# A change to a kernel

A Trainium2 kernel in Tile for eight cores. Each change is traced through the code before it is run; then its result is given, and at the end why.

## The inputs

From the reference program:

~~~python
kernel_name = 'mk_decoder_postln_d1_seqx_r4_9b294b'
~~~

The reference program's inputs, by name, type and shape, before any split over the cores:

~~~text
x: bfloat16 [4, 512, 256]
ctx_1024: bfloat16 [4, 512, 256]
mask_Bx1x1xS2_ff0: bfloat16 [4, 1, 1, 512]
L0_attn_Wq: bfloat16 [256, 256]
L0_attn_bq: bfloat16 [256]
L0_attn_Wk: bfloat16 [256, 256]
L0_attn_bk: bfloat16 [256]
L0_attn_Wv: bfloat16 [256, 256]
L0_attn_bv: bfloat16 [256]
L0_attn_Wg: bfloat16 [256, 1]
L0_attn_bg: bfloat16 [1]
L0_xattn_Wq: bfloat16 [256, 256]
L0_xattn_bq: bfloat16 [256]
L0_xattn_Wk: bfloat16 [256, 256]
L0_xattn_bk: bfloat16 [256]
L0_xattn_Wv: bfloat16 [256, 256]
L0_xattn_bv: bfloat16 [256]
L0_xattn_Wo: bfloat16 [256, 256]
L0_xattn_bo: bfloat16 [256]
L0_ffn_clip_x: bfloat16 [1]
L0_ffn_clip_down: bfloat16 [1]
L0_ffn_w_gate: bfloat16 [704, 256]
L0_ffn_w_up: bfloat16 [704, 256]
L0_ffn_w_down: bfloat16 [256, 704]
~~~

## The kernel

This version passes the check below. Lines that stand in the diff are not repeated here, as marked.

~~~python
import numpy as np
import ml_dtypes
import concourse.bass as bass
# ... lines 4 to 9 stand in the diff
OP = mybir.AluOpType
AX = mybir.AxisListType
# ... lines 12 to 22 stand in the diff
    return {
        "x": (("core_a", "core_b"), None, None),
        "ctx_1024": (("core_a", "core_b"), None, None),
        "mask_Bx1x1xS2_ff0": (("core_a", "core_b"), None, None, None),
        "L0_ffn_w_gate": (allax, None),
        "L0_ffn_w_up": (allax, None),
        "L0_ffn_w_down": (allax, None),
    }
def kernel(tc, ins, outs):
    nc = tc.nc
    out_flat = outs[0].flatten_outer_dims() if hasattr(outs[0], "flatten_outer_dims") else outs[0][:, :, :].flatten_outer_dims()
# ... lines 34 to 48 stand in the diff
        gath_d = ct([128, 8, 6, 32], BF, "gath_d")
# ... lines 50 to 92 stand in the diff
        nc.sync.dma_start(out=wu_g[:], in_=ins["L0_ffn_w_up"][:, :])
        wd_g = ct([32, FF], BF, "wdown_raw")
        nc.sync.dma_start(out=wd_g[:], in_=ins["L0_ffn_w_down"][:, :])
        nc.gpsimd.dma_start(out=bcol[:, 1:2], in_=ins["L0_ffn_clip_x"][:].unsqueeze(0).broadcast_to([128, 1]))
# ... lines 97 to 140 stand in the diff
            for t in range(4):
                p = ps.tile([128, 2, 128], BF, name=name + "_ps", tag="m")
                for k in range(2):
                    nc.tensor.transpose(p[:, k, :], src[:, t, k * 128 : (k + 1) * 128], identb[:])
                eng = engs[t % len(engs)]
                if eng is nc.scalar:
# ... lines 147 to 333 stand in the diff
            )
            p = ps.tile([128, 2, 128], BF, name="cT_ps", tag="m")
            for k in range(2):
                nc.tensor.transpose(p[:, k, :], cn[:, k * 128 : (k + 1) * 128], identb[:])
            cT = wp.tile([128, 2, 128], BF, name="cT")
            nc.vector.tensor_copy(out=cT[:], in_=p[:])
            p = psm("wo_ps")
            for k in range(2):
# ... lines 342 to 374 stand in the diff
            scl = wp.tile([npart, 1], F32, name=name + "_s")
            nc.vector.tensor_scalar(out=scl[:], in0=am[:], scalar1=1.0 / 127.0, scalar2=None, op0=OP.mult)
            inv = wp.tile([npart, 1], F32, name=name + "_i")
            nc.vector.reciprocal(inv[:], scl[:])
            t1 = wp.tile([npart, ncol], F32, name=name + "_t")
            nc.vector.tensor_scalar(out=t1[:], in0=raw[:], scalar1=inv[:], scalar2=127.0, op0=OP.mult, op1=OP.min)
            nc.vector.tensor_scalar(out=t1[:], in0=t1[:], scalar1=-128.0, scalar2=MAGIC, op0=OP.max, op1=OP.add)
            q = wp.tile([npart, ncol], BF, name=name + "_q")
            nc.vector.tensor_scalar(out=q[:], in0=t1[:], scalar1=MAGIC, scalar2=scl[:], op0=OP.subtract, op1=OP.mult)
            return q
        gsend = ct([128, 4, FR], BF, "gsend")
        dsend = ct([128, 6, 32], BF, "dsend")
        nc.gpsimd.memset(dsend[:], 0.0)
        gq = quant_w(wg_g, FR, D, "qg")
        uq = quant_w(wu_g, FR, D, "qu")
        dq = quant_w(wd_g, 32, FF, "qd")
        p = ps.tile([128, 4, FR], BF, name="wT_ps", tag="m")
        for n, q in enumerate((gq, uq)):
            for k in range(2):
                nc.tensor.transpose(p[:, 2 * n + k, :], q[:, k * 128 : (k + 1) * 128], identb[0:FR, 0:FR])
        nc.vector.tensor_copy(out=gsend[:], in_=p[:])
        p = ps.tile([128, 6, 32], BF, name="dT_ps", tag="m")
        for t in range(6):
            w = 128 if t < 5 else 64
            nc.tensor.transpose(p[0:w, t, :], dq[:, 128 * t : 128 * t + w], identb[0:32, 0:32])
        nc.vector.tensor_copy(out=dsend[:, 0:5, :], in_=p[:, 0:5, :])
        nc.vector.tensor_copy(out=dsend[0:64, 5, :], in_=p[0:64, 5, :])
        with tc.collective(replica_groups=GROUPS, shared_outs=[gath_gu[:], gath_d[:]], sems=2, stream="w") as cc:
            s0, s1 = cc.sems
            inc = cc.remote_dma_broadcast_einops(gath_gu[:], gsend[:], remote_sem=s0, repeat="R p a c -> S p a R c")
            inc1 = cc.remote_dma_broadcast_einops(gath_d[:], dsend[:], remote_sem=s1, repeat="R p a c -> S p R a c")
# ... lines 406 to 417 stand in the diff
            nc.vector.tensor_reduce(out=m[:], in_=mxcols, axis=AX.X, op=OP.max)
            p = ps.tile([1, 128], F32, name="gm_ps", tag="m")
            nc.tensor.transpose(p[:], m[:], identf[:])
            ms = ct([1, 1], F32, "gm_s" + str(which))
            nc.vector.tensor_reduce(out=ms[:], in_=p[:], axis=AX.X, op=OP.max)
            with tc.collective(replica_groups=GROUPS, shared_outs=[dst[:]], sems=1, stream=stream) as cc:
                (sem,) = cc.sems
                inc = cc.remote_dma_broadcast_einops(dst[:], ms[:], remote_sem=sem, repeat="R p f -> S p (R f)")
                cc.wait_inc(sem, inc, acquire=[dst[:]])
            p = ps.tile([128, 8], F32, name="gb_ps", tag="m")
            nc.tensor.matmul(p[:], lhsT=ones_row[:], rhs=dst[:], start=True, stop=True)
            gm = wp.tile([128, 1], F32, name="gm_g")
            nc.vector.tensor_reduce(out=gm[:], in_=p[:], axis=AX.X, op=OP.max)
            scl = ct([128, 1], F32, "gscl" + str(which))
            nc.vector.tensor_tensor(out=scl[:], in0=gm[:], in1=cl[:, which : which + 1], op=OP.mult)
            inv = ct([128, 1], F32, "ginv" + str(which))
            nc.vector.reciprocal(inv[:], scl[:])
            return scl, inv
        sx, ix = global_max(mx1[:], mx_all1, "m1", 0)
        nc.scalar.preload_act_table_set("silu_and_others")
        xt = ct([128, 2 * NQ], F32, "xq_t")
        xqT = ct([128, 2, NQ], BF, "xqT")
        nc.vector.tensor_scalar(out=xt[:], in0=x2T[:].rearrange("p k q -> p (k q)"), scalar1=ix[:], scalar2=127.0, op0=OP.mult, op1=OP.min)
        nc.vector.tensor_scalar(out=xt[:], in0=xt[:], scalar1=-128.0, scalar2=MAGIC, op0=OP.max, op1=OP.add)
        nc.vector.tensor_scalar(out=xqT[:].rearrange("p k q -> p (k q)"), in0=xt[:], scalar1=MAGIC, scalar2=None, op0=OP.subtract)
        hT = ct([128, 6, NQ], F32, "hT")
        mx2 = ct([128, 4], F32, "mx2")
        nc.vector.memset(mx2[:], 0.0)
        for uu in range(3):
            pg = ps.tile([128, 2, 2, NQ], F32, name="ffn_ps", tag="s")
            for n in range(2):
                for tt in range(2):
                    t = 2 * uu + tt
                    w = 128 if t < 5 else 64
                    for k in range(2):
                        nc.tensor.matmul(
                            pg[0:w, n, tt, :], lhsT=gath_gu[:, 2 * n + k, :, :].rearrange("p r c -> p (r c)")[:, 128 * t : 128 * t + w], rhs=xqT[:, k, :], start=(k == 0), stop=(k == 1)
                        )
            sil = wp.tile([128, 2, NQ], F32, name="sil")
            parts = [(128, slice(0, 2))] if uu < 2 else [(128, slice(0, 1)), (64, slice(1, 2))]
            for i, (np_, sl) in enumerate(parts):
                nc.scalar.activation(out=sil[0:np_, sl, :], in_=pg[0:np_, 0, sl, :], func=ACT.Silu, scale=sx[0:np_, :])
                hs = hT[0:np_, 2 * uu + sl.start : 2 * uu + sl.stop, :]
                nc.vector.scalar_tensor_tensor(
                    out=hs.rearrange("p a q -> p (a q)"), in0=pg[0:np_, 1, sl, :].rearrange("p a q -> p (a q)"), scalar=sx[0:np_, :],
                    in1=sil[0:np_, sl, :].rearrange("p a q -> p (a q)"), op0=OP.mult, op1=OP.mult,
                )
                nc.vector.tensor_reduce(out=mx2[0:np_, uu + i : uu + i + 1], in_=hs, axis=AX.XY, op=OP.max, apply_absolute_value=True)
        sh, ihv = global_max(mx2[:], mx_all2, "m2", 1)
        hq = ct([128, 6, NQ], BF, "hq")
        for uu in range(3):
            parts = [(128, 2 * uu, 2 * uu + 2)] if uu < 2 else [(128, 4, 5), (64, 5, 6)]
            for np_, lo, hi in parts:
                hv = hT[0:np_, lo:hi, :].rearrange("p a q -> p (a q)")
                nc.vector.tensor_scalar(out=hv, in0=hv, scalar1=ihv[0:np_, :], scalar2=127.0, op0=OP.mult, op1=OP.min)
                nc.vector.tensor_scalar(out=hv, in0=hv, scalar1=-128.0, scalar2=MAGIC, op0=OP.max, op1=OP.add)
                nc.vector.tensor_scalar(out=hq[0:np_, lo:hi, :].rearrange("p a q -> p (a q)"), in0=hv, scalar1=MAGIC, scalar2=None, op0=OP.subtract)
        yb = ct([128, 2, D], BF, "yb")
        for t in range(2):
            p = psm("dn_ps")
            for it in range(6):
                np_ = 128 if it < 5 else 64
                nc.tensor.matmul(
                    p[:, 0:D], lhsT=hq[0:np_, it, t * 128 : (t + 1) * 128], rhs=gath_d[0:np_, :, it, :],
                    start=(it == 0), stop=(it == 5),
# ... lines 483 to 489 stand in the diff
                cc.wait_inc(sem, inc, acquire=[fin[:, t, :, :]])
            eng = nc.sync if t == 0 else nc.scalar
            eng.dma_start(out=out_flat.rearrange("(r t p) d -> t p r d", t=2, p=128)[t], in_=fin[:, t, :, :])
~~~

## The check

Each version is built for the chip and then run in the instruction-level simulator with its race detector on. The run must end, and the outputs must be finite and agree with the reference within bounds. A version can fail by a data race, a semaphore race, a deadlock, NaN or inf, wrong values, a read of memory that it has not written, or a refusal by the build. The simulator fills memory that was never written with NaN and refuses most reads of bytes that still belong to an earlier tile. Tile gives a tile its slot at its first write; tiles of one tag take their slots in the order in which the code first writes them, while other ready work may be reordered; a deadlock over slots is found when the kernel is built.

## Change 1, to the kernel above

~~~diff
--- before.py
+++ after.py
@@ -4,6 +4,7 @@
 import concourse.tile as tile
 from concourse import mybir
 F32 = mybir.dt.float32
+F16 = mybir.dt.float16
 BF = mybir.dt.bfloat16
 I32 = mybir.dt.int32
 ACT = mybir.ActivationFunctionType
@@ -12,11 +13,11 @@
 S = 512
 D = 256
 H = 16
-DH = 16
 NQ = 256
 FF = 704
 FR = 88
 MAGIC = 12582912.0
+LN510 = float(np.log(510.0))
 GROUPS = [list(range(8))]
 def input_shard_spec():
     allax = ("core_a", "core_b", "hbm")
@@ -34,15 +35,21 @@
     ident_np = np.eye(128, dtype=np.float32)
     identb_d = nc.inline_tensor(ident_np.astype(ml_dtypes.bfloat16), name="ident_bf")
     identf_d = nc.inline_tensor(ident_np, name="ident_f32")
-    sgn_np = np.stack([np.full((128, 1), -256.0, np.float32), np.full((128, 1), 256.0, np.float32)])
-    sgn_d = nc.inline_tensor(sgn_np, name="half_shift")
+    par = (np.arange(128) // 16) % 2
+    cst_d = nc.inline_tensor(np.stack([1.0 - par, par, np.full(128, 1e-5), np.zeros(128)], 1).astype(np.float32), name="cst")
+    dist = np.zeros((2, 128, 4, NQ), np.float32)
+    for hf in range(2):
+        j = np.arange(128)[:, None, None] + 128 * np.arange(4)[None, :, None]
+        i = np.arange(NQ)[None, None, :] + hf * NQ
+        dist[hf] = 2.0 - np.abs(i - j)
+    dist_d = nc.inline_tensor(dist.reshape(2, 128, 4 * NQ).astype(np.float16), name="dist")
     with (
         tc.sbuf_pool(name="const", bufs=1) as cp,
         tc.sbuf_pool(name="work", bufs=2) as wp,
-        tc.sbuf_pool(name="probs", bufs=4) as pp,
+        tc.sbuf_pool(name="probs", bufs=8) as pp,
         tc.psum_pool(name="ps", bufs=2) as ps,
     ):
-        nc.scalar.preload_act_table_set("exp_and_others")
+        nc.scalar.preload_act_table_set("natural_log_exp_and_others")
         def ct(shape, dt, name):
             return cp.tile(shape, dt, name=name)
         gath_gu = ct([128, 4, 8, FR], BF, "gath_gu")
@@ -50,43 +57,46 @@
         mx_all1 = ct([1, 8], F32, "mx_all1")
         mx_all2 = ct([1, 8], F32, "mx_all2")
         fin = ct([128, 2, 8, 256], BF, "fin")
-        half = nc.sync.partition_id() % 2
-        own_off = half * 256
-        oth_off = (1 - half) * 256
-        x_d = ins["x"]
         xa = ct([128, 4, D], BF, "xa")
-        nc.sync.dma_start(out=xa[:, 0:2, :], in_=x_d[0, bass.ds(own_off, 256), :].rearrange("(t p) d -> p t d", p=128))
-        nc.sync.dma_start(out=xa[:, 2:4, :], in_=x_d[0, bass.ds(oth_off, 256), :].rearrange("(t p) d -> p t d", p=128))
+        nc.sync.dma_start(out=xa[:], in_=ins["x"][0].rearrange("(t p) d -> p t d", p=128))
         identb = ct([128, 128], BF, "identb")
         nc.scalar.dma_start(out=identb[:], in_=identb_d[:, :])
         def load_w(name, eng):
             t = ct([128, 2, D], BF, name + "_raw")
             eng.dma_start(out=t[:], in_=ins[name][:, :].rearrange("(k p) n -> p k n", p=128))
             return t
-        wk1 = load_w("L0_attn_Wk", nc.scalar)
+        wk1 = load_w("L0_attn_Wk", nc.sync)
         wq1 = load_w("L0_attn_Wq", nc.scalar)
-        wg = ct([128, 2, 1], BF, "wg")
-        nc.gpsimd.dma_start(out=wg[:], in_=ins["L0_attn_Wg"][:, :].rearrange("(k p) n -> p k n", p=128))
-        brow = ct([1, 4, D], BF, "brow")
-        for n, nm in enumerate(["L0_attn_bq", "L0_attn_bk", "L0_xattn_bq", "L0_xattn_bk"]):
-            nc.gpsimd.dma_start(out=brow[:, n, :], in_=ins[nm][:].unsqueeze(0))
-        wv1 = load_w("L0_attn_Wv", nc.sync)
+        rows1 = ct([3, D], BF, "rows1")
+        nc.gpsimd.dma_start(out=rows1[0:1, :], in_=ins["L0_attn_bk"][:].unsqueeze(0))
+        nc.gpsimd.dma_start(out=rows1[1:2, :], in_=ins["L0_attn_bq"][:].unsqueeze(0))
+        nc.gpsimd.dma_start(out=rows1[2:3, :], in_=ins["L0_attn_Wg"][:, :].rearrange("p n -> n p"))
         bcol = ct([128, 4], BF, "bcol")
         nc.gpsimd.dma_start(out=bcol[:, 0:1], in_=ins["L0_attn_bg"][:].unsqueeze(0).broadcast_to([128, 1]))
-        sgn = ct([128, 1], F32, "sgn")
-        nc.sync.dma_start(out=sgn[:], in_=sgn_d[bass.ds(half, 1), :, :].rearrange("a p n -> (a p) n"))
+        cst = ct([128, 4], F32, "cst")
+        nc.sync.dma_start(out=cst[:], in_=cst_d[:, :])
+        wv1 = load_w("L0_attn_Wv", nc.scalar)
+        dsti = ct([128, 4, NQ], F16, "dsti")
+        half = nc.sync.partition_id() % 2
+        nc.sync.dma_start(out=dsti[:].rearrange("p k q -> p (k q)"), in_=dist_d[bass.ds(half, 1), :, :].rearrange("a p n -> (a p) n"))
         ca = ct([128, 4, D], BF, "ca")
         nc.sync.dma_start(out=ca[:], in_=ins["ctx_1024"][0].rearrange("(t p) d -> p t d", p=128))
-        wk2 = load_w("L0_xattn_Wk", nc.scalar)
+        wk2 = load_w("L0_xattn_Wk", nc.sync)
         wv2 = load_w("L0_xattn_Wv", nc.sync)
-        wq2 = load_w("L0_xattn_Wq", nc.scalar)
+        wq2 = load_w("L0_xattn_Wq", nc.sync)
         wo2 = load_w("L0_xattn_Wo", nc.sync)
         bv1b = ct([128, D], BF, "bv1b")
         nc.gpsimd.dma_start(out=bv1b[:], in_=ins["L0_attn_bv"][:].unsqueeze(0).broadcast_to([128, D]))
+        rows2 = ct([3, D], BF, "rows2")
+        nc.gpsimd.dma_start(out=rows2[0:1, :], in_=ins["L0_xattn_bk"][:].unsqueeze(0))
+        nc.gpsimd.dma_start(out=rows2[1:2, :], in_=ins["L0_xattn_bq"][:].unsqueeze(0))
+        nc.gpsimd.dma_start(out=rows2[2:3, :], in_=ins["L0_xattn_bv"][:].unsqueeze(0))
+        mrow = ct([128, 4], BF, "mrow")
+        nc.gpsimd.dma_start(
+            out=mrow[:], in_=ins["mask_Bx1x1xS2_ff0"][0, 0, 0, :].rearrange("(k p) -> p k", p=128), allow_slow_non_contiguous=True
+        )
         bob = ct([128, D], BF, "bob")
         nc.gpsimd.dma_start(out=bob[:], in_=ins["L0_xattn_bo"][:].unsqueeze(0).broadcast_to([128, D]))
-        bv2c = ct([128, 2], BF, "bv2c")
-        nc.gpsimd.dma_start(out=bv2c[:], in_=ins["L0_xattn_bv"][:].rearrange("(k p) -> p k", p=128), allow_slow_non_contiguous=True)
         wg_g = ct([FR, D], BF, "wgate_raw")
         nc.sync.dma_start(out=wg_g[:], in_=ins["L0_ffn_w_gate"][:, :])
         wu_g = ct([FR, D], BF, "wup_raw")
@@ -97,44 +107,14 @@
         nc.gpsimd.dma_start(out=bcol[:, 2:3], in_=ins["L0_ffn_clip_down"][:].unsqueeze(0).broadcast_to([128, 1]))
         identf = ct([128, 128], F32, "identf")
         nc.sync.dma_start(out=identf[:], in_=identf_d[:, :])
-        mrow = ct([128, 4], BF, "mrow")
-        nc.gpsimd.dma_start(
-            out=mrow[:], in_=ins["mask_Bx1x1xS2_ff0"][0, 0, 0, :].rearrange("(k p) -> p k", p=128), allow_slow_non_contiguous=True
-        )
-        wpad = {}
-        for nm in ("wk1", "wq1", "wk2", "wq2"):
-            wpad[nm] = ct([128, 2, H, 32], BF, nm + "_pad")
-            nc.gpsimd.memset(wpad[nm][:], 0.0)
-        bpad = ct([1, 4, H, 32], BF, "bpad")
-        nc.gpsimd.memset(bpad[:], 0.0)
-        one1 = ct([1, 1], BF, "one1")
-        nc.vector.memset(one1[:], 1.0)
+        even, odd, eps = cst[:, 0:1], cst[:, 1:2], cst[:, 2:3]
+        pe_off = (nc.tensor.partition_id() % 2) * NQ
+        pool_off = (nc.gpsimd.partition_id() % 2) * 2
         ones_row = ct([1, 128], F32, "ones_row")
         nc.vector.memset(ones_row[:], 1.0)
         v1 = ct([128, 4, H, 17], BF, "v1")
-        nc.gpsimd.memset(v1[:], 1.0)
+        nc.vector.memset(v1[:, :, :, 16], 1.0)
         v2 = ct([128, 4, H, 17], BF, "v2")
-        def pad_copy(eng, nm, raw):
-            eng.tensor_copy(
-                out=wpad[nm][:, :, :, 0:16].rearrange("p k h d -> p (k h) d"),
-                in_=raw[:].rearrange("p k (h d) -> p (k h) d", d=16),
-            )
-        pad_copy(nc.vector, "wk1", wk1)
-        pad_copy(nc.vector, "wq1", wq1)
-        nc.vector.tensor_copy(
-            out=bpad[:, :, :, 0:16].rearrange("p k h d -> p (k h) d"),
-            in_=brow[:].rearrange("p k (h d) -> p (k h) d", d=16),
-        )
-        wgb = ct([128, 2, 128], BF, "wgb")
-        nc.vector.tensor_copy(out=wgb[:], in_=wg[:].broadcast_to([128, 2, 128]))
-        b_half = ct([128, 1], F32, "b_half")
-        nc.vector.tensor_scalar(out=b_half[:], in0=bcol[:, 0:1], scalar1=0.5, scalar2=None, op0=OP.mult)
-        nij = ct([128, 4, NQ], F32, "nij")
-        for hf in range(2):
-            nc.gpsimd.iota(
-                nij[:, 2 * hf : 2 * hf + 2, :], pattern=[[-128, 2], [1, NQ]], base=0, channel_multiplier=-1,
-                allow_small_or_imprecise_dtypes=True,
-            )
         def psm(name):
             return ps.tile([128, 512], F32, name=name, tag="m")
         def transpose_tokens(src, dstT, name, engs):
@@ -147,187 +127,195 @@
                     nc.scalar.copy(out=dstT[:, :, t * 128 : (t + 1) * 128], in_=p[:])
                 else:
                     eng.tensor_copy(out=dstT[:, :, t * 128 : (t + 1) * 128], in_=p[:])
+        def bias_cols(rows, name):
+            p = ps.tile([128, 2, 3], F32, name=name + "_ps", tag="o")
+            for k in range(2):
+                nc.tensor.matmul(p[:, k, :], lhsT=rows[:, k * 128 : (k + 1) * 128], rhs=identb[0:3, 0:3], start=True, stop=True)
+            return p
+        def q_bias(bcols, col, name):
+            t = ct([128, 2, 2], F32, name)
+            nc.vector.tensor_scalar(out=t[:, 0, :], in0=bcols[:, :, col], scalar1=even, scalar2=None, op0=OP.mult)
+            nc.vector.tensor_scalar(out=t[:, 1, :], in0=bcols[:, :, col], scalar1=odd, scalar2=None, op0=OP.mult)
+            return t
+        def proj_K(dst, w, srcT, bcols, name, engs):
+            for g in range(2):
+                p = psm(name + "_ps")
+                for k in range(2):
+                    nc.tensor.matmul(p[:], lhsT=w[:, k, g * 128 : (g + 1) * 128], rhs=srcT[:, k, :], start=(k == 0), stop=(k == 1))
+                if engs[g] is nc.scalar:
+                    nc.scalar.activation(out=dst[:, g, :], in_=p[:], func=ACT.Identity, bias=bcols[:, g, 0:1], scale=1.0)
+                else:
+                    nc.vector.tensor_scalar(out=dst[:, g, :], in0=p[:], scalar1=bcols[:, g, 0:1], scalar2=None, op0=OP.add)
+        def proj_V(dst, w, srcT, name, engs, kscale=None):
+            for tp in range(2):
+                p = psm(name + "_ps")
+                for t in range(2):
+                    for k in range(2):
+                        nc.tensor.matmul(
+                            p[:, t * D : (t + 1) * D], lhsT=srcT[:, k, (2 * tp + t) * 128 : (2 * tp + t + 1) * 128], rhs=w[:, k, :], start=(k == 0), stop=(k == 1)
+                        )
+                if kscale is None:
+                    src = p[:].rearrange("p (a d) -> p a d", d=16)
+                    dd = dst[:, 2 * tp : 2 * tp + 2, :, 0:16].rearrange("p t h d -> p (t h) d")
+                    if engs[tp] is nc.scalar:
+                        nc.scalar.copy(out=dd, in_=src)
+                    else:
+                        nc.vector.tensor_copy(out=dd, in_=src)
+                else:
+                    for t in range(2):
+                        nc.vector.tensor_scalar(
+                            out=dst[:, 2 * tp + t, :, 0:16], in0=p[:, t * D : (t + 1) * D].rearrange("p (h d) -> p h d", d=16),
+                            scalar1=kscale[:, 2 * tp + t : 2 * tp + t + 1], scalar2=None, op0=OP.mult,
+                        )
         xT = ct([128, 2, S], BF, "xT")
         transpose_tokens(xa, xT, "xT", [nc.vector, nc.scalar])
-        bias_c = ct([128, 4, 4], F32, "bias_c")
-        pb = ps.tile([128, 4, 4], F32, name="pb", tag="m")
-        for n in range(4):
-            for g in range(4):
-                nc.tensor.matmul(
-                    pb[:, n, g : g + 1], lhsT=bpad[:, n, 4 * g : 4 * g + 4, :].rearrange("p a b -> p (a b)"), rhs=one1[:], start=True, stop=True
-                )
-        nc.vector.tensor_copy(out=bias_c[:], in_=pb[:])
+        pb1 = bias_cols(rows1, "b1")
+        bc1 = ct([128, 2, 3], F32, "bc1")
+        nc.vector.tensor_copy(out=bc1[:], in_=pb1[:])
+        wgb = ct([128, 2, 128], BF, "wgb")
+        nc.vector.tensor_copy(out=wgb[:], in_=pb1[:, :, 2:3].broadcast_to([128, 2, 128]))
+        qb1 = q_bias(bc1, 1, "qb1")
+        k1T = ct([128, 2, S], BF, "k1T")
+        q1x = ct([128, 2, 2, NQ], BF, "q1x")
+        proj_K(k1T, wk1, xT, bc1, "k1", [nc.scalar, nc.vector])
+        for g in range(2):
+            p = psm("q1_ps")
+            for k in range(2):
+                nc.tensor.matmul(p[:, 0:NQ], lhsT=wq1[:, k, g * 128 : (g + 1) * 128], rhs=xT[:, k, bass.ds(pe_off, NQ)], start=(k == 0), stop=(k == 1))
+            nc.scalar.activation(out=q1x[:, g, 0, :], in_=p[:, 0:NQ], func=ACT.Identity, bias=qb1[:, 0, g : g + 1], scale=even)
+            nc.vector.tensor_scalar(out=q1x[:, g, 1, :], in0=p[:, 0:NQ], scalar1=odd, scalar2=qb1[:, 1, g : g + 1], op0=OP.mult, op1=OP.add)
         pz = psm("pz")
         for k in range(2):
-            nc.tensor.matmul(pz[:, 0:NQ], lhsT=wgb[:, k, :], rhs=xT[:, k, 0:NQ], start=(k == 0), stop=(k == 1))
+            nc.tensor.matmul(pz[:, 0:NQ], lhsT=wgb[:, k, :], rhs=xT[:, k, bass.ds(pe_off, NQ)], start=(k == 0), stop=(k == 1))
         for t in range(4):
             for k in range(2):
                 nc.tensor.matmul(
-                    pz[:, NQ + t : NQ + t + 1], lhsT=xT[:, k, t * 128 : (t + 1) * 128], rhs=wg[:, k, :], start=(k == 0), stop=(k == 1)
+                    pz[:, NQ + t : NQ + t + 1], lhsT=xT[:, k, t * 128 : (t + 1) * 128], rhs=wgb[:, k, 0:1], start=(k == 0), stop=(k == 1)
                 )
-        th = ct([128, NQ + 4], F32, "th")
-        nc.scalar.activation(out=th[:], in_=pz[:, 0 : NQ + 4], func=ACT.Tanh, bias=b_half[:], scale=0.5)
-        LN510 = float(np.log(510.0))
+        bgf = ct([128, 1], F32, "bgf")
+        nc.vector.tensor_copy(out=bgf[:], in_=bcol[:, 0:1])
+        ea = ct([128, NQ + 4], F32, "ea")
+        u = ct([128, NQ + 4], F32, "u")
+        z = ct([128, NQ + 4], F32, "z")
+        nc.vector.tensor_scalar(out=ea[:], in0=pz[:, 0 : NQ + 4], scalar1=bgf[:], scalar2=60.0, op0=OP.add, op1=OP.min)
+        nc.scalar.activation(out=ea[:], in_=ea[:], func=ACT.Exp)
+        nc.vector.tensor_scalar(out=ea[:], in0=ea[:], scalar1=1.0, scalar2=None, op0=OP.add)
+        nc.vector.reciprocal(u[:], ea[:])
         wrow = ct([128, NQ], F32, "wrow")
-        lnb = ct([128, 1], F32, "lnb")
-        nc.vector.memset(lnb[:], 0.5 * LN510)
-        nc.scalar.activation(out=wrow[:], in_=th[:, 0:NQ], func=ACT.Exp, bias=lnb[:], scale=-0.5 * LN510)
-        emask = ct([128, 4], F32, "emask")
-        nc.scalar.activation(out=emask[:], in_=mrow[:], func=ACT.Exp, scale=-1e9)
-        def proj_T(dst, wp_t, srcT, ncols, bias_idx, name, engs):
-            for g in range(4):
-                p = psm(name + "_ps")
-                for k in range(2):
-                    nc.tensor.matmul(
-                        p[:, 0:ncols],
-                        lhsT=wp_t[:, k, 4 * g : 4 * g + 4, :].rearrange("p a b -> p (a b)"),
-                        rhs=srcT[:, k, 0:ncols],
-                        start=(k == 0),
-                        stop=(k == 1),
-                    )
-                eng = engs[g % len(engs)]
-                if eng is nc.scalar:
-                    nc.scalar.activation(out=dst[:, g, 0:ncols], in_=p[:, 0:ncols], func=ACT.Identity, bias=bias_c[:, bias_idx, g : g + 1], scale=1.0)
-                else:
-                    eng.tensor_scalar(out=dst[:, g, 0:ncols], in0=p[:, 0:ncols], scalar1=bias_c[:, bias_idx, g : g + 1], scalar2=None, op0=OP.add)
-        def proj_V(dst, w, srcT, name, engs, kscale=None):
-            for t in range(4):
-                p = psm(name + "_ps")
-                for k in range(2):
-                    nc.tensor.matmul(p[:, 0:D], lhsT=srcT[:, k, t * 128 : (t + 1) * 128], rhs=w[:, k, :], start=(k == 0), stop=(k == 1))
-                eng = engs[t % len(engs)]
-                src = p[:, 0:D].rearrange("p (h d) -> p h d", d=16)
-                if kscale is not None:
-                    eng.tensor_scalar(out=dst[:, t, :, 0:16], in0=src, scalar1=kscale[:, t : t + 1], scalar2=None, op0=OP.mult)
-                elif eng is nc.scalar:
-                    nc.scalar.copy(out=dst[:, t, :, 0:16], in_=src)
-                else:
-                    eng.tensor_copy(out=dst[:, t, :, 0:16], in_=src)
-        k1T = ct([128, 4, S], BF, "k1T")
-        q1T = ct([128, 4, NQ], BF, "q1T")
-        proj_T(k1T, wpad["wk1"], xT, S, 1, "k1", [nc.scalar, nc.vector])
-        proj_T(q1T, wpad["wq1"], xT, NQ, 0, "q1", [nc.vector, nc.scalar])
+        nc.scalar.activation(out=wrow[:], in_=u[:, 0:NQ], func=ACT.Exp, scale=LN510)
+        nc.vector.tensor_scalar(out=z[:], in0=u[:], scalar1=-1.0, scalar2=1.0, op0=OP.mult, op1=OP.add)
+        zj1 = ct([128, 4], F32, "zj1")
+        nc.vector.tensor_scalar(out=zj1[:], in0=z[:, NQ : NQ + 4], scalar1=1.0, scalar2=None, op0=OP.add)
+        ub = ct([128, NQ], BF, "ub")
+        zb = ct([128, NQ], BF, "zb")
+        nc.gpsimd.tensor_copy(out=ub[:], in_=u[:, 0:NQ])
+        nc.gpsimd.tensor_copy(out=zb[:], in_=z[:, 0:NQ])
         pen = ct([128, 2, 4, 128], BF, "pen")
-        u = ct([128, NQ], F32, "u")
-        z = ct([128, NQ], F32, "z")
-        w2 = ct([128, NQ], F32, "w2")
-        zj = ct([128, 4], F32, "zj")
-        nc.vector.tensor_scalar(out=zj[:], in0=th[:, NQ : NQ + 4], scalar1=0.5, scalar2=0.5, op0=OP.mult, op1=OP.add)
-        nc.vector.tensor_scalar(out=u[:], in0=th[:, 0:NQ], scalar1=-0.5, scalar2=0.5, op0=OP.mult, op1=OP.add)
-        nc.vector.tensor_scalar(out=z[:], in0=th[:, 0:NQ], scalar1=0.5, scalar2=0.5, op0=OP.mult, op1=OP.add)
-        nc.vector.tensor_scalar(out=w2[:], in0=wrow[:], scalar1=2.0, scalar2=None, op0=OP.add)
-        nabs = ct([128, 4, NQ], F32, "nabs")
-        nc.scalar.activation(out=nabs[:, 0:2, :], in_=nij[:, 0:2, :], func=ACT.Abs)
-        nc.scalar.activation(out=nabs[:, 2:4, :], in_=nij[:, 2:4, :], func=ACT.Abs, bias=sgn[:], scale=1.0)
-        def penalty(t):
+        pA = ct([128, 4, NQ], BF, "pA")
+        pB = ct([128, 4, NQ], BF, "pB")
+        def pen_relu():
+            for kt in range(4):
+                nc.vector.tensor_scalar(out=pA[:, kt, :], in0=u[:, 0:NQ], scalar1=z[:, NQ + kt : NQ + kt + 1], scalar2=0.0, op0=OP.subtract, op1=OP.max)
+                nc.vector.tensor_scalar(out=pB[:, kt, :], in0=z[:, 0:NQ], scalar1=zj1[:, kt : kt + 1], scalar2=-1.0, op0=OP.subtract, op1=OP.max)
+        def penalty(t, eng):
             q = slice(t * 128, (t + 1) * 128)
-            ub = u[:, q].unsqueeze(1).broadcast_to([128, 4, 128])
-            zb = z[:, q].unsqueeze(1).broadcast_to([128, 4, 128])
-            wb = w2[:, q].unsqueeze(1).broadcast_to([128, 4, 128])
-            zjb = zj[:].unsqueeze(2).broadcast_to([128, 4, 128])
-            a1 = wp.tile([128, 4, 128], F32, name="a1")
-            a2 = wp.tile([128, 4, 128], F32, name="a2")
-            sc = wp.tile([128, 4, 128], F32, name="sc")
-            nc.gpsimd.tensor_tensor(out=a1[:], in0=ub, in1=zjb, op=OP.subtract)
-            nc.gpsimd.tensor_tensor(out=a2[:], in0=ub, in1=zjb, op=OP.add)
-            nc.vector.tensor_tensor(out=sc[:], in0=wb, in1=nabs[:, :, q], op=OP.subtract)
-            nc.vector.scalar_tensor_tensor(out=a1[:], in0=a1[:], scalar=0.0, in1=ub, op0=OP.max, op1=OP.mult)
-            nc.vector.scalar_tensor_tensor(out=a2[:], in0=a2[:], scalar=1.0, in1=zb, op0=OP.min, op1=OP.mult)
-            nc.vector.tensor_tensor(out=a1[:], in0=a1[:], in1=a2[:], op=OP.add)
-            nc.vector.scalar_tensor_tensor(out=a1[:], in0=sc[:], scalar=1.0, in1=a1[:], op0=OP.min, op1=OP.mult)
-            nc.vector.tensor_scalar(out=pen[:, t, :, :], in0=a1[:], scalar1=1e-32, scalar2=None, op0=OP.max)
-        def attn_tile(kT, qT, v, t, name, with_pen, mcol=None):
+            sc = wp.tile([128, 4, 128], F32, name="pen_sc")
+            scb = wp.tile([128, 4, 128], BF, name="pen_scb")
+            nc.gpsimd.tensor_tensor(out=sc[:], in0=dsti[:, :, q], in1=wrow[:, q].unsqueeze(1).broadcast_to([128, 4, 128]), op=OP.add)
+            nc.gpsimd.tensor_scalar(out=scb[:], in0=sc[:], scalar1=1.0, scalar2=1e-32, op0=OP.min, op1=OP.max)
+            eng.tensor_tensor(out=pA[:, :, q], in0=pA[:, :, q], in1=ub[:, q].unsqueeze(1).broadcast_to([128, 4, 128]), op=OP.mult)
+            eng.tensor_tensor(out=pB[:, :, q], in0=pB[:, :, q], in1=zb[:, q].unsqueeze(1).broadcast_to([128, 4, 128]), op=OP.mult)
+            eng.tensor_tensor(out=pA[:, :, q], in0=pA[:, :, q], in1=pB[:, :, q], op=OP.subtract)
+            eng.tensor_tensor(out=pA[:, :, q], in0=pA[:, :, q], in1=scb[:], op=OP.mult)
+            nc.vector.tensor_scalar(out=pen[:, t, :, :], in0=pA[:, :, q], scalar1=1e-32, scalar2=None, op0=OP.max)
+        def attn_tile(kT, qx, v, t, name, with_pen):
             O = ps.tile([128, H, 17], F32, name=name + "_O", tag="o")
-            for unit in range(8):
-                g, jj = unit // 2, 2 * (unit % 2)
-                sc = ps.tile([128, 2, 4, 128], F32, name=name + "_S", tag="s")
-                for a in range(2):
-                    r = slice(32 * (jj + a), 32 * (jj + a) + 16)
-                    for kt in range(4):
-                        nc.tensor.matmul(
-                            sc[:, a, kt, :],
-                            lhsT=kT[r, g, kt * 128 : (kt + 1) * 128],
-                            rhs=qT[r, g, t * 128 : (t + 1) * 128],
-                            start=True,
-                            stop=True,
+            for g in range(2):
+                for pp2 in range(2):
+                    Ps = []
+                    for kh in range(2):
+                        sc = ps.tile([128, 2, 2, 2, 128], F32, name=name + "_S", tag="s")
+                        for kt in range(2):
+                            for a in range(2):
+                                r = slice(32 * (2 * pp2 + a), 32 * (2 * pp2 + a) + 32)
+                                nc.tensor.matmul(
+                                    sc[:, a, :, kt, :],
+                                    lhsT=kT[r, g, (2 * kh + kt) * 128 : (2 * kh + kt + 1) * 128],
+                                    rhs=qx[r, g, :, t * 128 : (t + 1) * 128],
+                                    start=True,
+                                    stop=True,
+                                )
+                        P = pp.tile([128, 4, 2, 128], BF, name=name + "_P", tag="P")
+                        nc.scalar.activation(
+                            out=P[:].rearrange("p h k q -> p (h k q)"), in_=sc[:].rearrange("p a b k q -> p (a b k q)"), func=ACT.Exp, scale=0.25
                         )
-                P = pp.tile([128, 2, 4, 128], BF, name=name + "_P", tag="P")
-                nc.scalar.activation(out=P[:], in_=sc[:], func=ACT.Exp, scale=0.25)
-                if with_pen:
-                    P2 = pp.tile([128, 2, 4, 128], BF, name=name + "_P2", tag="P2")
-                    nc.vector.tensor_tensor(
-                        out=P2[:].rearrange("p a k q -> p a (k q)"),
-                        in0=P[:].rearrange("p a k q -> p a (k q)"),
-                        in1=pen[:, t, :, :].rearrange("p k q -> p (k q)").unsqueeze(1).broadcast_to([128, 2, 512]),
-                        op=OP.mult,
-                    )
-                    P = P2
-                for a in range(2):
-                    h = g * 4 + jj + a
-                    for kt in range(4):
-                        nc.tensor.matmul(O[:, h, :], lhsT=P[:, a, kt, :], rhs=v[:, kt, h, :], start=(kt == 0), stop=(kt == 3))
+                        if with_pen:
+                            nc.vector.tensor_tensor(
+                                out=P[:].rearrange("p h k q -> p h (k q)"),
+                                in0=P[:].rearrange("p h k q -> p h (k q)"),
+                                in1=pen[:, t, 2 * kh : 2 * kh + 2, :].rearrange("p k q -> p (k q)").unsqueeze(1).broadcast_to([128, 4, 256]),
+                                op=OP.mult,
+                            )
+                        Ps.append(P)
+                    for hh in range(4):
+                        h = 8 * g + 4 * pp2 + hh
+                        for kt in range(4):
+                            nc.tensor.matmul(O[:, h, :], lhsT=Ps[kt // 2][:, hh, kt % 2, :], rhs=v[:, kt, h, :], start=(kt == 0), stop=(kt == 3))
             return O
-        def normalize(O, name):
+        def normalize(O):
             rc = wp.tile([128, H], F32, name="rc")
             nc.vector.reciprocal(rc[:], O[:, :, 16])
             return rc
-        def layernorm(r, outs_, name):
+        def ln_stats(r):
             st = wp.tile([128, 6], F32, name="st")
             nc.vector.bn_stats(out=st[:], in_=r)
             mv = wp.tile([128, 2], F32, name="mv")
             nc.vector.bn_aggr(out=mv[:], in_=st[:])
-            ve = wp.tile([128, 1], F32, name="ve")
-            nc.vector.tensor_scalar(out=ve[:], in0=mv[:, 1:2], scalar1=1e-5, scalar2=None, op0=OP.add)
-            y = wp.tile([128, 1], F32, name="y")
-            ih = wp.tile([128, 1], I32, name="ih")
-            nc.vector.tensor_scalar(out=ih[:], in0=ve[:].bitcast(I32), scalar1=1, scalar2=None, op0=OP.logical_shift_right)
-            nc.vector.tensor_scalar(out=y[:].bitcast(I32), in0=ih[:], scalar1=-1.0, scalar2=1597463007.0, op0=OP.mult, op1=OP.add)
-            b = wp.tile([128, 1], F32, name="b")
-            for _ in range(3):
-                nc.vector.scalar_tensor_tensor(out=b[:], in0=y[:], scalar=ve[:], in1=y[:], op0=OP.mult, op1=OP.mult)
-                nc.vector.tensor_scalar(out=b[:], in0=b[:], scalar1=-0.5, scalar2=1.5, op0=OP.mult, op1=OP.add)
-                nc.vector.tensor_tensor(out=y[:], in0=y[:], in1=b[:], op=OP.mult)
-            for o in outs_:
-                nc.vector.tensor_scalar(out=o, in0=r, scalar1=mv[:, 0:1], scalar2=y[:], op0=OP.subtract, op1=OP.mult)
+            y = wp.tile([128, 2], F32, name="y")
+            nc.scalar.activation(out=y[:, 0:1], in_=mv[:, 1:2], func=ACT.Ln, bias=eps, scale=1.0)
+            nc.scalar.activation(out=y[:, 1:2], in_=y[:, 0:1], func=ACT.Exp, scale=-0.5)
+            return mv[:, 0:1], y[:, 1:2]
+        def ln_apply(eng, o, r, mean, rstd):
+            eng.tensor_scalar(out=o, in0=r, scalar1=mean, scalar2=rstd, op0=OP.subtract, op1=OP.mult)
         xb = ct([128, 2, D], F32, "xb")
         x1 = ct([128, 2, D], F32, "x1")
         x1b = ct([128, 2, D], BF, "x1b")
         x1r = ct([128, 2, D], F32, "x1r")
         x1T = ct([128, 2, NQ], BF, "x1T")
-        q2T = ct([128, 4, NQ], BF, "q2T")
+        q2x = ct([128, 2, 2, NQ], BF, "q2x")
         cbias = ct([128, D], F32, "cbias")
         def post_self(O, t):
-            rc = normalize(O, "s")
+            rc = normalize(O)
             r = wp.tile([128, D], F32, name="r1")
             nc.vector.tensor_tensor(
                 out=r[:].rearrange("p (h d) -> p h d", d=16), in0=O[:, :, 0:16], in1=rc[:].unsqueeze(2).broadcast_to([128, H, 16]), op=OP.mult
             )
             nc.vector.tensor_tensor(out=r[:], in0=r[:], in1=xb[:, t, :], op=OP.add)
-            layernorm(r[:], [x1b[:, t, :], x1[:, t, :]], "ln1")
+            mean, rstd = ln_stats(r[:])
+            ln_apply(nc.vector, x1b[:, t, :], r[:], mean, rstd)
+            ln_apply(nc.gpsimd, x1[:, t, :], r[:], mean, rstd)
             p = ps.tile([128, 2, 128], BF, name="x1T_ps", tag="m")
             for k in range(2):
                 nc.tensor.transpose(p[:, k, :], x1b[:, t, k * 128 : (k + 1) * 128], identb[:])
             nc.vector.tensor_copy(out=x1T[:, :, t * 128 : (t + 1) * 128], in_=p[:])
-            p = ps.tile([128, 4, 128], F32, name="q2_ps", tag="m")
-            for g in range(4):
+            p = ps.tile([128, 2, 128], F32, name="q2_ps", tag="m")
+            for g in range(2):
                 for k in range(2):
                     nc.tensor.matmul(
-                        p[:, g, :],
-                        lhsT=wpad["wq2"][:, k, 4 * g : 4 * g + 4, :].rearrange("p a b -> p (a b)"),
-                        rhs=x1T[:, k, t * 128 : (t + 1) * 128],
-                        start=(k == 0),
-                        stop=(k == 1),
+                        p[:, g, :], lhsT=wq2[:, k, g * 128 : (g + 1) * 128], rhs=x1T[:, k, t * 128 : (t + 1) * 128], start=(k == 0), stop=(k == 1)
                     )
-            nc.vector.tensor_tensor(
-                out=q2T[:, :, t * 128 : (t + 1) * 128], in0=p[:], in1=bias_c[:, 2, :].unsqueeze(2).broadcast_to([128, 4, 128]), op=OP.add
-            )
+            for b, m in enumerate((even, odd)):
+                nc.vector.scalar_tensor_tensor(
+                    out=q2x[:, :, b, t * 128 : (t + 1) * 128], in0=p[:], scalar=m, in1=qb2[:, b, :].unsqueeze(2).broadcast_to([128, 2, 128]),
+                    op0=OP.mult, op1=OP.add,
+                )
             nc.gpsimd.tensor_tensor(out=x1r[:, t, :], in0=x1[:, t, :], in1=cbias[:], op=OP.add)
         x2 = ct([128, 2, D], F32, "x2")
         x2b = ct([128, 2, D], BF, "x2b")
         x2T = ct([128, 2, NQ], BF, "x2T")
         mx1 = ct([128, 2], F32, "mx1")
         def post_cross(O, t):
-            rc = normalize(O, "c")
+            rc = normalize(O)
             cn = wp.tile([128, D], BF, name="cn")
             nc.vector.tensor_tensor(
                 out=cn[:].rearrange("p (h d) -> p h d", d=16), in0=O[:, :, 0:16], in1=rc[:].unsqueeze(2).broadcast_to([128, H, 16]), op=OP.mult
@@ -342,33 +330,42 @@
                 nc.tensor.matmul(p[:, 0:D], lhsT=cT[:, k, :], rhs=wo2[:, k, :], start=(k == 0), stop=(k == 1))
             r = wp.tile([128, D], F32, name="r2")
             nc.vector.tensor_tensor(out=r[:], in0=p[:, 0:D], in1=x1r[:, t, :], op=OP.add)
-            layernorm(r[:], [x2b[:, t, :], x2[:, t, :]], "ln2")
+            mean, rstd = ln_stats(r[:])
+            ln_apply(nc.vector, x2b[:, t, :], r[:], mean, rstd)
+            ln_apply(nc.vector, x2[:, t, :], r[:], mean, rstd)
             nc.vector.tensor_reduce(out=mx1[:, t : t + 1], in_=x2[:, t, :], axis=AX.X, op=OP.max, apply_absolute_value=True)
             p = ps.tile([128, 2, 128], BF, name="x2T_ps", tag="m")
             for k in range(2):
                 nc.tensor.transpose(p[:, k, :], x2b[:, t, k * 128 : (k + 1) * 128], identb[:])
             nc.scalar.copy(out=x2T[:, :, t * 128 : (t + 1) * 128], in_=p[:])
-        penalty(0)
-        proj_V(v1, wv1, xT, "v1", [nc.vector])
-        nc.gpsimd.tensor_tensor(out=xb[:], in0=xa[:, 0:2, :], in1=bv1b[:].unsqueeze(1).broadcast_to([128, 2, D]), op=OP.add)
-        O10 = attn_tile(k1T, q1T, v1, 0, "a1", True)
-        penalty(1)
-        pad_copy(nc.vector, "wk2", wk2)
-        pad_copy(nc.vector, "wq2", wq2)
+        pen_relu()
+        penalty(0, nc.vector)
+        proj_V(v1, wv1, xT, "v1", [nc.vector, nc.vector])
+        O10 = attn_tile(k1T, q1x, v1, 0, "a1", True)
+        nc.gpsimd.tensor_tensor(out=xb[:], in0=xa[:, bass.ds(pool_off, 2), :], in1=bv1b[:].unsqueeze(1).broadcast_to([128, 2, D]), op=OP.add)
+        penalty(1, nc.gpsimd)
         cT_all = ct([128, 2, S], BF, "cT_all")
         transpose_tokens(ca, cT_all, "ctxT", [nc.vector])
-        k2T = ct([128, 4, S], BF, "k2T")
-        proj_T(k2T, wpad["wk2"], cT_all, S, 3, "k2", [nc.vector])
-        proj_V(v2, wv2, cT_all, "v2", [nc.vector], kscale=emask)
-        nc.vector.tensor_copy(out=v2[:, :, :, 16], in_=emask[:].unsqueeze(2).broadcast_to([128, 4, H]))
+        pb2 = bias_cols(rows2, "b2")
+        bc2 = ct([128, 2, 3], F32, "bc2")
+        nc.vector.tensor_copy(out=bc2[:], in_=pb2[:])
+        qb2 = q_bias(bc2, 1, "qb2")
         bv2b = ct([128, 2, 128], BF, "bv2b")
-        nc.vector.tensor_copy(out=bv2b[:], in_=bv2c[:].unsqueeze(2).broadcast_to([128, 2, 128]))
+        nc.gpsimd.tensor_copy(out=bv2b[:], in_=bc2[:, :, 2:3].broadcast_to([128, 2, 128]))
+        post_self(O10, 0)
+        k2T = ct([128, 2, S], BF, "k2T")
+        proj_K(k2T, wk2, cT_all, bc2, "k2", [nc.vector, nc.vector])
         p = psm("cb_ps")
         for k in range(2):
             nc.tensor.matmul(p[:, 0:D], lhsT=bv2b[:, k, :], rhs=wo2[:, k, :], start=(k == 0), stop=(k == 1))
         nc.vector.tensor_tensor(out=cbias[:], in0=p[:, 0:D], in1=bob[:], op=OP.add)
-        post_self(O10, 0)
-        O11 = attn_tile(k1T, q1T, v1, 1, "a1", True)
+        O11 = attn_tile(k1T, q1x, v1, 1, "a1", True)
+        emask = ct([128, 4], F32, "emask")
+        nc.scalar.activation(out=emask[:], in_=mrow[:], func=ACT.Exp, scale=-1e9)
+        proj_V(v2, wv2, cT_all, "v2", [nc.vector, nc.vector], kscale=emask)
+        nc.gpsimd.tensor_copy(out=v2[:, :, :, 16], in_=emask[:].unsqueeze(2).broadcast_to([128, 4, H]))
+        O20 = attn_tile(k2T, q2x, v2, 0, "a2", False)
+        post_self(O11, 1)
         def quant_w(raw, npart, ncol, name):
             am = wp.tile([npart, 1], F32, name=name + "_am")
             nc.vector.tensor_reduce(out=am[:], in_=raw[:], axis=AX.X, op=OP.max, apply_absolute_value=True)
@@ -406,12 +403,12 @@
             cc.wait_inc(s0, inc, acquire=[gath_gu[:]])
             cc.wait_inc(s1, inc1, acquire=[gath_d[:]])
         cl = ct([128, 2], F32, "cl")
-        nc.scalar.activation(out=cl[:], in_=bcol[:, 1:3], func=ACT.Tanh, scale=0.5)
-        nc.vector.tensor_scalar(out=cl[:], in0=cl[:], scalar1=0.5 / 127.0, scalar2=0.5 / 127.0, op0=OP.mult, op1=OP.add)
-        post_self(O11, 1)
-        O20 = attn_tile(k2T, q2T, v2, 0, "a2", False)
+        nc.vector.tensor_scalar(out=cl[:], in0=bcol[:, 1:3], scalar1=-1.0, scalar2=60.0, op0=OP.mult, op1=OP.min)
+        nc.scalar.activation(out=cl[:], in_=cl[:], func=ACT.Exp)
+        nc.vector.tensor_scalar(out=cl[:], in0=cl[:], scalar1=127.0, scalar2=127.0, op0=OP.mult, op1=OP.add)
+        nc.vector.reciprocal(cl[:], cl[:])
+        O21 = attn_tile(k2T, q2x, v2, 1, "a2", False)
         post_cross(O20, 0)
-        O21 = attn_tile(k2T, q2T, v2, 1, "a2", False)
         post_cross(O21, 1)
         def global_max(mxcols, dst, stream, which):
             m = wp.tile([128, 1], F32, name="gm_l")
@@ -483,7 +480,8 @@
                 )
             r = wp.tile([128, D], F32, name="r3")
             nc.vector.scalar_tensor_tensor(out=r[:], in0=p[:, 0:D], scalar=sh[:], in1=x2[:, t, :], op0=OP.mult, op1=OP.add)
-            layernorm(r[:], [yb[:, t, :]], "ln3")
+            mean, rstd = ln_stats(r[:])
+            ln_apply(nc.vector, yb[:, t, :], r[:], mean, rstd)
             with tc.collective(replica_groups=GROUPS, shared_outs=[fin[:, t, :, :]], sems=1, stream="f%d" % t) as cc:
                 (sem,) = cc.sems
                 inc = cc.remote_dma_broadcast_einops(fin[:, t, :, :], yb[:, t, :], remote_sem=sem, repeat="R p f -> S p R f")
~~~

### Trace

1. The diff, in order.
 - Names: adds `F16` and `LN510`; drops `DH`.
 - Constants and pools: adds `cst` and `dist`; `probs` goes to 8 buffers; the ACT table preload becomes `natural_log_exp_and_others`.
 - Loads: `xa` is in absolute token order; `rows1`, `rows2`, `cst` and `dsti` replace `brow`, `wg`, `sgn` and `bv2c`.
 - Padding, `iota` and `nabs` are removed; `pe_off` and `pool_off` are added.
 - Helpers `bias_cols`, `q_bias`, `proj_K`, `proj_V`; the gate moves from Tanh to Exp; new `pen_relu` and `penalty`.
 - `attn_tile` uses 32-row operands with tags `s`, `P`, `o`; layer norm is split and uses Ln/Exp; `post_self` writes `q2x`.
 - The main sequence is reordered: `bias_cols(rows2)`, `post_self`, `proj_K`, `cbias`, attention.
 - `cl` is built from Exp; `post_cross` and the tail call the split norm.

2. PSUM space. Tag `m` peaks at 512 fp32, one bank, times 2. Tag `s` is [128,2,2,2,128] fp32, 4096 bytes, two banks, times 2. Tag `o` is 16*17*4 = 1088 bytes, padded to one bank, times 2. The sum is 2+4+2 = 8 banks, exactly the eight that exist.

3. Do the `o` slots lock? First writes come in the order `b1_ps`, O10, `b2_ps`, O11, O20, O21. `b1_ps` is last read by the `wgb` copy, before O10's work. `b2_ps` replaces it and is read only by the `bc2` copy. O11 takes a slot that `b2_ps` or O10 has left, and O10's readers are in `post_self(O10, 0)`, which stands ahead of O11. O20 takes the other of the two. O21 takes O11's slot after `post_self(O11, 1)`, also printed earlier. No cycle forms here.

4. Score matmuls. For g=0, pp2=0, a=0, `r` is 0:32; for a=1 it is 32:64; for pp2=1, a=1 it is 96:128. Output `sc[:, a, :, kt, :]` has a stride of 2*2*128*4 = 2048 bytes in `a`, so the two row tiles write different banks, which the Trainium skill's PSUM page requires of concurrent row tiles. With kt=0 and kt=1 in one `a`, the row tile is the same. Reuse of a slot by another pp2 follows the Exp read of that slot. The bank hazard closes.

5. Head mapping. `par` is 0 for partitions 0–15 and 1 for 16–31. `q1x[:, g, 0, :]` keeps even 16-row halves and `[..., 1, :]` odd ones, bias included, so a 32-row contraction with b selects head 8g+4pp2+2a+b. Flattening `p a b k q` into P makes hh = 2a+b, matching `h = 8 * g + 4 * pp2 + hh`. For g=1, pp2=1, hh=3 this gives h=15, the last head. `kt // 2` and `kt % 2` pick the right P for kt=3: second tile, index 1.

6. P slots. Each (g, pp2) group makes two P tiles and drops both after its O matmuls; eight slots hold four groups. The in-place penalty multiply reads and writes one tile in the same order, so Tile's tracked dependencies cover it.

7. Penalty arithmetic. u = 1/(1+exp(x)) and z = 1-u. pA = max(u-zj, 0). pB = max(z-(1+zj), -1) = -min(u+zj, 1). `pA*u - pB*z` equals the old sum. `dsti` is 2-|i-j|, plus `wrow`, clipped to at most 1, as before. The row offset `hf * NQ` agrees with `pe_off`, and `xa` at `pool_off` picks token tiles 0–1 or 2–3. Values hold.

8. GpSimd operands. The added or changed GpSimd instructions take `u`, `z`, `bc2`, `emask`, `sc`, `dsti`, `xa` and other operands, all SBUF; `bv2b` comes from `bc2`, not from `pb2`. The ban on GpSimd reaching PSUM is respected.

9. Writers before readers in the new order, for the first `post_self(O10, 0)`.
 - `xb` is written by the GpSimd add after O10, before the call.
 - `qb2` is written by `q_bias(bc2, 1, "qb2")`, before the call.
 - `wq2` is loaded at the top.
 - The unchanged last line of `post_self` is `nc.gpsimd.tensor_tensor(out=x1r[:, t, :], in0=x1[:, t, :], in1=cbias[:], op=OP.add)`. Who has written `cbias` by then?

10. The only printed writer of `cbias` is `nc.vector.tensor_tensor(out=cbias[:], in0=p[:, 0:D], in1=bob[:], op=OP.add)`. Before the change it stood directly ahead of `post_self(O10, 0)`. Now the call comes after the `bv2b` copy, and `k2T`, `proj_K` and `psm("cb_ps")` with this write come later. `cbias = ct([128, D], F32, "cbias")` only names the tile and fills nothing.

11. Could scheduling rescue the read? Tile records dependencies from the order in which instructions are traced. The t=0 read precedes the write, so it gains no read-after-write edge; the later write is instead held behind it as write-after-read. Reordering may not move the write ahead. The tile also has no slot, since a slot comes at first write. All 256 columns on 128 partitions are read with no earlier writer, on every core. For t=1 the read follows the write and is sound; only t=0 is broken.

12. Consequence downstream: `x1r[:, 0, :]` feeds `r` in `post_cross(O20, 0)`, hence the first token tile's output. NaN would reach it, but the unwritten read is met first.

13. Remaining places. `emask` is written before `proj_V(v2, ...)` and the `v2[..., 16]` copy. `cl` = 1/(127+127exp(-c)) equals sigmoid/127. Ln uses `eps` = 1e-5 from `cst`; its Exp with scale -0.5 gives the reciprocal root. `bias_cols` contracts three written rows. None adds a fault.

14. Weighing: the layout, slot and value checks close, while the read of `cbias` in the first `post_self` has no writer ahead of it on any schedule. The forecast is a read of memory never written, raised when that GpSimd add is traced or run; a build that trips over a tile without a slot, or a stall on it, is the less likely form.

Verdict before the run: it reads memory that it has not written, or goes out of bounds (chance of passing: 3 in 100).

### Result

The version read memory that it had not written, or went out of bounds.

~~~text
concourse.bass_interp.WorkerFailure: Worker process crashed during simulation: 1 (exit code 1), 2 (exit code 1), 3 (exit code 1), 4 (exit code 1), 5 (exit code 1), 6 (exit code 1), 7 (exit code 1), 8 (exit code 1)
Worker 1 raised RuntimeError: Attempt to read data for sbuf tensor cbias_258 (id: 59) accessed memory that's uninitialized
(The other workers' errors are in this exception's `raised`, and on stderr.)
~~~

## Trying a fix

Step 10 found this fault: the uninitialized `cbias_258` of workers 1 to 8 is the tile `cbias`, read by `post_self(O10, 0)` before its only write. Moving the `cb_ps` block ahead of the call supplies the write and keeps the call before `proj_K`.

~~~diff
--- before.py
+++ after.py
@@ -353,11 +353,11 @@
         bv2b = ct([128, 2, 128], BF, "bv2b")
         nc.gpsimd.tensor_copy(out=bv2b[:], in_=bc2[:, :, 2:3].broadcast_to([128, 2, 128]))
-        post_self(O10, 0)
-        k2T = ct([128, 2, S], BF, "k2T")
-        proj_K(k2T, wk2, cT_all, bc2, "k2", [nc.vector, nc.vector])
         p = psm("cb_ps")
         for k in range(2):
             nc.tensor.matmul(p[:, 0:D], lhsT=bv2b[:, k, :], rhs=wo2[:, k, :], start=(k == 0), stop=(k == 1))
         nc.vector.tensor_tensor(out=cbias[:], in0=p[:, 0:D], in1=bob[:], op=OP.add)
+        post_self(O10, 0)
+        k2T = ct([128, 2, S], BF, "k2T")
+        proj_K(k2T, wk2, cT_all, bc2, "k2", [nc.vector, nc.vector])
         O11 = attn_tile(k1T, q1x, v1, 1, "a1", True)
         emask = ct([128, 4], F32, "emask")
~~~

The add into `x1r[:, 0, :]` now follows the full write of `cbias`, whose inputs `bv2b`, `wo2` and `bob` are all written earlier, so a true dependency orders the two. `cb_ps` only changes its turn in tag `m`, is released by one vector add, and leaves PSUM at 8 banks. The remaining risk is a fault the stop had hidden, in the second attention, the Ln/Exp norm or the bf16 penalty bounds; those checks read sound. Chance of passing: 88 in 100.

The patched version passed the check.

The pass confirms that `cbias` is written before its first read and that no other fault lay hidden under this check; the patched version was not run on a chip. The patch cures the fault and keeps `post_self(O10, 0)` ahead of `proj_K`. It gives up the call's place ahead of the `cb_ps` block. Moving only the add into `x1r` out of `post_self`, to a point after the `cbias` write, would serve too.

## Why change 1 failed

The rule that decides the case is the check's own: a read of bytes that nothing has written, by an instruction such as this add, is refused. Before the change, order alone protected the add, since the `cbias` write stood directly before `post_self(O10, 0)`.

A chip would be harmed too (not run): the code makes the add read whatever those bytes held, and that sum goes through `x1r[:, 0, :]` into `post_cross(O20, 0)` and the output.

The trace in hindsight. Steps 9 to 11 decided it, by asking who has written `cbias` when `post_self(O10, 0)` reads it.

Step 14 left the form open between a read and a build failure; the result settles it as a read in simulation. The patched version passed, so no second fault showed.

To carry over. When a change moves a helper's call earlier, or a writer later, list every tile the helper reads, its unchanged last lines included, and check that the bytes read are still written earlier in the code, ahead of the call or inside the helper before the read.
